# A change to a kernel

A Trainium2 kernel in raw Bass. Each change is traced through the code before it is run; then its result is given, and at the end why.

## The inputs

From the reference program:

~~~python
kernel_name = 'mk_recurrent_d1_jaxref_r8_1667d9'
~~~

The reference program's inputs, by name, type and shape:

~~~text
L0_attn_hidden_states: float32 [2, 1024, 256]
L0_attn_in_proj_w: float32 [1344, 256]
L0_attn_conv_w: float32 [768, 4]
L0_attn_conv_b: float32 [768]
L0_attn_dt_bias: float32 [64]
L0_attn_A_log: float32 [64]
L0_attn_D: float32 [64]
L0_attn_norm_w: float32 [512]
L0_attn_out_proj_w: float32 [256, 512]
L0_ffn_router_w: float32 [256, 8]
L0_ffn_gate_w: float32 [8, 256, 512]
L0_ffn_up_w: float32 [8, 256, 512]
L0_ffn_down_w: float32 [8, 512, 256]
~~~

## The kernel

This version passes the check below. Parts that the changes do not touch are left out, as marked.

~~~python
from contextlib import ExitStack
import concourse.bass as bass
import numpy as np
from concourse import mybir
FP32 = mybir.dt.float32
I32 = mybir.dt.int32
U32 = mybir.dt.uint32
ALU = mybir.AluOpType
ACT = mybir.ActivationFunctionType
AX = mybir.AxisListType
P = 128
BATCH, SEQ, DM = 2, 1024, 256
DIN, HEADS, HD, NST, KC = 512, 64, 8, 128, 4
EXPERTS, DFF = 8, 512
EPS = 1e-5
TOK = BATCH * SEQ
TILES = TOK // P
TB = SEQ // P
GT = 4
GROUPS = TILES // GT
GW = GT * P
QB = TB // GT
DK = DM // P
HB = DIN // P
XB = HB + 2
LEVELS = 7
SUF, NEXT = LEVELS - 1, LEVELS
SLOTS = NEXT + 1
XSLOTS = SUF + 1
KF = DFF // P
NT = TILES + EXPERTS - 1
WE = DK * DFF * 2 + KF * DM
RW = HEADS + EXPERTS
XW = DM + 2
OW = DM + 1
ZW = OW + DM
FXN = 4
RING_A, RING_D = 3, 5
C_ID, C_SUM, C_ONE, C_TRI, C_SHIFT = 0, 1, SLOTS + 1, SLOTS + 2, SLOTS + 3
C_MASK = C_SHIFT + 1
C_REACH = C_MASK + LEVELS - 1
N_CONST = C_REACH + 4
V_BIAS, V_ALOG, V_D = 0, HEADS, 2 * HEADS
# ... lines 44 to 58 left out
def log1p_coefficients():
    cheb = np.polynomial.chebyshev.Chebyshev.interpolate(
        lambda u: np.log1p(u) / u, LOG1P_DEGREE, domain=[0, 1])
    power = cheb.convert(kind=np.polynomial.Polynomial, domain=[-1, 1], window=[-1, 1])
    return [float(c) for c in power(np.polynomial.Polynomial([0.5, 1.0])).coef]
BLOCKS = HB + XB
CUT = [0, 2, 5, 8]
CHUNKS = {"rank": (1, 0), "conv": (0, 1), "flush": (0, 0), "pair": (3, 0), "head": (1, 1), "norm": (0, 0),
          "mid": (0, 5), "turn": (2, 0), "tail": (1, 0)}
ORDER = [*range(HB, BLOCKS), *range(HB)]
# ... lines 69 to 87 left out
def schedule():
    first = [("conv", 0, i) for i in ORDER]
    steps = first[:3] + [("rank", 0, 0)] + first[3:] + [("flush", 0, ORDER[-1]), ("pair", 0, 0), ("head", 0, 0),
                                                        ("turn", 0, 0)]
    for b in range(BATCH):
        steps += steps_of(b * TB, b == BATCH - 1)
    out, place, a, d = [], {}, 3 * GROUPS, 0
    for kind, t, i in steps:
        place[kind, t, i] = (a, d)
        out.append((kind, t, i, a, d))
        a, d = a + CHUNKS[kind][0], d + CHUNKS[kind][1]
    return out, place, a, d
def mixer_moe_kernel(nc, x_in, w_main, w_dr, conv_c, head_v, norm_c, w_out, w_gate, w_up, w_down,
                     consts, out):
    STEPS, AT, A_END, D_END = schedule()
    FIRST = STEPS.index(("pair", 0, 0, *AT["pair", 0, 0]))
    A_P1 = 3 * GROUPS
    COEF = log1p_coefficients()
    x_dram = x_in.rearrange("(t p) d -> p t d", p=P)
    xs_dram = nc.dram_tensor("x_by_expert", [NT * P, XW], FP32).ap()
    z_dram = nc.dram_tensor("final_rows", [TOK + 2, DM], FP32).ap()
    o_dram = nc.dram_tensor("mixer_rows", [TOK + 2, ZW], FP32).ap()
    xs_tiles = xs_dram.rearrange("(t p) d -> p t d", p=P)
    o_tiles = o_dram[0:TOK, :].rearrange("(t p) d -> p t d", p=P)
    with ExitStack() as ctx:
        def sb(name, cols, dt=FP32):
            return ctx.enter_context(nc.sbuf_tensor(name, [P, cols], dt))
        def sem(name):
            return ctx.enter_context(nc.semaphore(name))
        CONST = sb("CONST", N_CONST * P)[:, :].rearrange("p (m t) -> p m t", m=N_CONST)
        W_MAIN = sb("W_MAIN", DK * 2 * (DIN + P))[:, :].rearrange("p (k n) -> p k n", k=DK)
        W_DR = sb("W_DR", DK * RW)[:, :].rearrange("p (k n) -> p k n", k=DK)
        CONVC = sb("CONVC", XB * 5)[:, :].rearrange("p (b j) -> p b j", j=5)
        HEADV = sb("HEADV", 3 * HEADS)
        DPART = sb("DPART", 1)
        NORMC = sb("NORMC", HB)
        W_OUT = sb("W_OUT", HB * DM)[:, :].rearrange("p (b n) -> p b n", b=HB)
        DT = sb("DT", TILES * HEADS)
        DA = sb("DA", TILES * HEADS)
        PROB = sb("PROB", TILES)
        POS = sb("POS", TILES, U32)
        EXPERT_OF = sb("EXPERT_OF", NT + 1, I32)
        MHALF = sb("MHALF", TILES)
        EA = sb("EA", HEADS)
        ZERO = sb("ZERO", XW)[:, :]
        ARENA_COLS = 41740
        ARENA = sb("ARENA", ARENA_COLS)
        EARLY = 4
        WEXP_FLAT = ARENA[:, FXN * XW:FXN * XW + EXPERTS * WE]
        WEXP = WEXP_FLAT.rearrange("p (e c) -> p e c", e=EXPERTS)
        place = [0]
        def part(cols):
            at = place[0]
            place[0] += cols
            assert place[0] <= ARENA_COLS, place[0]
            return ARENA[:, at:at + cols]
        XNT = part(DK * TOK).rearrange("p (k t) -> p k t", k=DK)
        HIST = part(XB * (KC - 1)).rearrange("p (b j) -> p b j", b=XB)
        CARRY = part(XB * (KC - 1)).rearrange("p (b j) -> p b j", b=XB)
        CTERM = part(XB * (KC - 1)).rearrange("p (b j) -> p b j", b=XB)
        XBC, GATE = [], []
        for _ in range(2):
            XBC.append(part(XB * GW).rearrange("p (b t) -> p b t", b=XB))
            GATE.append(part(HB * GW).rearrange("p (b t) -> p b t", b=HB))
            if len(GATE) == 1:
                part(max(0, FXN * XW + EARLY * WE - place[0]))
        conv_end = place[0]
        XS = [part(XSLOTS * DIN).rearrange("p (l c) -> p l c", l=XSLOTS) for _ in range(2)]
        E = part(SLOTS * P).rearrange("p (l c h) -> p l c h", l=SLOTS, c=2)
        ETOT = [part(P).rearrange("p (c h) -> p c h", c=2) for _ in range(2)]
        E2 = [part(XSLOTS * HEADS).rearrange("p (l h) -> p l h", l=XSLOTS) for _ in range(2)]
        GM = [part((LEVELS - 1) * P).rearrange("p (l t) -> p l t", l=LEVELS - 1) for _ in range(2)]
        GD = [part(2) for _ in range(2)]
        GJUNK = part(2 * P)
        W0 = [part(P) for _ in range(2)]
        W1 = [part(P) for _ in range(2)]
        ET = [part(DIN) for _ in range(2)]
        ETN = [part(P) for _ in range(2)]
        ETS = [part(P) for _ in range(2)]
        SPW, SPP = part(2 * HEADS), part(2 * HEADS)
        DAR = [part(4 * HEADS).rearrange("p (c r h) -> p c r h", c=2, r=2) for _ in range(2)]
        Y = [part(DIN).rearrange("p (b t) -> p b t", b=HB) for _ in range(2)]
        PR = part(DIN // 2)
        HG = [part(DIN).rearrange("p (b t) -> p b t", b=HB) for _ in range(2)]
        SQ = [part(DIN).rearrange("p (b t) -> p b t", b=HB) for _ in range(2)]
        S = part(DIN)
        S1 = part(DIN)
        BT = [part(P) for _ in range(2)]
        XT = [part(DIN) for _ in range(2)]
        O = [part(OW) for _ in range(2)]
        ZERO1 = part(XW)
        place[0] = conv_end
        X = part(TILES * XW).rearrange("p (t d) -> p t d", d=XW)
        XN = X
        XNS = [part(GT * DM).rearrange("p (c d) -> p c d", c=GT) for _ in range(2)]
        XTS = [part(GT * DM).rearrange("p (c k t) -> p c k t", c=GT, k=DK) for _ in range(2)]
        STATS = part(TILES * 6).rearrange("p (t s) -> p t s", t=TILES)
        MV = part(TILES * 2).rearrange("p (t s) -> p t s", t=TILES)
        VE = part(TILES)
        RS = part(TILES)
        DTR = part(TILES * RW)
        TE = TILES * EXPERTS
        SIG, R1, R2, HOT, RANK, TOTS = (part(TE) for _ in range(6))
        CUM = [part(TE), part(TE)]
        IOTA, IOTAF = part(EXPERTS), part(EXPERTS)
        IOTAT, IOTATF = part(NT * EXPERTS), part(NT * EXPERTS)
        FIRST_OF = part(TILES)
        CNTI, CNTS = part(EXPERTS).bitcast(I32), part(EXPERTS).bitcast(I32)
        CNTF, BASE128 = part(EXPERTS), part(EXPERTS)
        ENDS = [part(EXPERTS), part(EXPERTS)]
        LE = part(NT * EXPERTS)
        EXF = part(NT)
        POSF = part(TILES)
        IOTAK = part(TILES)
        place[0] = 0
        FX = [part(XW) for _ in range(FXN)]
        place[0] = FXN * XW + EXPERTS * WE
        FXT = [part(DM).rearrange("p (k t) -> p k t", k=DK) for _ in range(2)]
        FT = [part(DFF) for _ in range(2)]
        FG = [part(DFF) for _ in range(2)]
        FH = [part(DFF) for _ in range(2)]
        FHT = [part(DFF).rearrange("p (k t) -> p k t", k=KF) for _ in range(2)]
        TZ = [part(DM) for _ in range(2)]
        FY = [part(DM) for _ in range(2)]
        TOKENS = part(NT).bitcast(U32)
        ZG = [part(ZW) for _ in range(FXN)]
        RV = [part(1) for _ in range(FXN)]
        RN = [part(1) for _ in range(FXN)]
        GATED = [part(DM) for _ in range(2)]
        PROD = [part(DM) for _ in range(2)]
        BANKS = [ctx.enter_context(nc.psum_tensor(f"BANK{i}", [P, 512], FP32)) for i in range(RING_A + RING_D)]
        BA, BD = BANKS[:RING_A], BANKS[RING_A:]
        def sems(names):
            return [sem(n) for n in names.split()]
        a_written, a_moved, d_written, d_moved = sems("a_written a_moved d_written d_moved")
# ... lines 223 to 233 left out
        e2_ready, x_scaled, s1_ready, y0_ready = sems("e2_ready x_scaled s1_ready y0_ready")
        gd_ready, w0_ready, w1_ready, hg_ready, sq_made, p_chain, y_chain = sems(
            "gd_ready w0_ready w1_ready hg_ready sq_made p_chain y_chain")
# ... lines 237 to 247 left out
        def ident():
            return CONST[:, C_ID, :]
        def odd(ap, lev):
            m = 1 << lev
            if len(ap.shape) == 2:
                return ap.rearrange("p (q o m) -> p q o m", o=2, m=m)[:, :, 1, :]
            return ap.rearrange("p b (q o m) -> p b q o m", o=2, m=m)[:, :, :, 1, :]
        BX, BG, BU, BH = ([BANKS[i], BANKS[4 + i]] for i in range(4))
        Z_CHUNKS = (LEVELS - 1) // 2
        OFF, NEW = Z_CHUNKS, Z_CHUNKS + 1
        def bank_of_a(n):
            return BA[n % RING_A]
        def bank_of_d(n):
            return BD[n % RING_D]
        def a_of(kind, t, j=0):
            return AT[kind, t, 0][0] + j + 1
        def d_of(kind, t, j=0):
            return AT[kind, t, 0][1] + j + 1
        def conv_of(q, i):
            return AT["conv", q, i][1] + 1
        def before(q, i):
            n = ORDER.index(i)
            return None if n == 0 or (q > 0 and n in CUT) else ORDER[n - 1]
        def nth_acc(q, i):
            return q * XB + i - HB + 1
        def nth_tanh(q, i):
            return q * BLOCKS + ORDER.index(i) + 1
        def cols_of(t):
            return slice((t % GT) * P, (t % GT + 1) * P)
        def heads_of(ap, t, n=1):
            return ap[:, t * HEADS:(t + n) * HEADS]
        def load_expert(e):
            signal = expert_loaded[e]
            nc.sync.dma_start(WEXP[:, e, 0:DK * DFF].rearrange("p (k n) -> p k n", k=DK),
                            w_gate[e].rearrange("(k p) n -> p k n", p=P)).then_inc(signal, 16)
            nc.sync.dma_start(WEXP[:, e, DK * DFF:2 * DK * DFF].rearrange("p (k n) -> p k n", k=DK),
                            w_up[e].rearrange("(k p) n -> p k n", p=P)).then_inc(signal, 16)
            nc.sync.dma_start(WEXP[:, e, 2 * DK * DFF:].rearrange("p (k n) -> p k n", k=KF),
                            w_down[e].rearrange("(k p) n -> p k n", p=P)).then_inc(signal, 16)
        @block.sync
        def _(sp):
# ... lines 289 to 295 left out
            sp.dma_start(CONST[:, C_SUM:, :], consts_dram[:, C_SUM:, :]).then_inc(consts_in, 16)
            sp.dma_start(HEADV[:, :], head_v[0:1, :].to_broadcast([P, 3 * HEADS])).then_inc(consts_in, 16)
            for r in range(2):
                sp.dma_start(DPART[r * HEADS:(r + 1) * HEADS, :],
                             head_v[:, V_D:V_D + HEADS].rearrange("o h -> h o")).then_inc(consts_in, 16)
            sp.dma_start(CONVC, conv_c.rearrange("p (b j) -> p b j", j=KC + 1)).then_inc(consts_in, 16)
            sp.dma_start(NORMC[:, :], norm_c).then_inc(consts_in, 16)
# ... lines 303 to 305 left out
            for par, unused in enumerate((ZERO, ZERO1)):
                n = (NT + 1 - par) // 2
                sp.dma_start(xs_tiles[:, par::2, :], unused.unsqueeze(1).to_broadcast([P, n, XW])).then_inc(slots_zeroed, 16)
            sp.dma_start(o_dram[0:TOK, OW:ZW], x_in).then_inc(rows_made, 16)
            sp.dma_start(o_dram[TOK:TOK + 2, 0:OW], ZERO[0:2, 0:OW]).then_inc(rows_made, 16)
            sp.dma_start(o_dram[TOK:TOK + 2, OW:ZW], ZERO[0:2, 0:DM]).then_inc(rows_made, 16)
            for t in range(TILES):
                sp.wait_ge(a_moved, a_of("tail", t))
                sp.dma_start(o_tiles[:, t:t + 1, 0:OW], O[t % 2].unsqueeze(1)).then_inc(o_stored[t % 2], 16)
                if t == TB + GT:
                    sp.wait_ge(hg_ready, TB + GT)
                    sp.wait_ge(scattered, 16 * TILES)
                    for k in range(FXN):
                        sp.dma_start(FX[k].unsqueeze(1), xs_tiles[:, k:k + 1, :]).then_inc(fx_loaded[k], 16)
                    for e in range(EARLY):
                        load_expert(e)
# ... lines 322 to 325 left out
            def load_x(k, slot):
                sp.wait_ge(fh_ready, k - (FXN - 1))
                sp.dma_start(FX[slot].unsqueeze(1), xs_tiles[:, bass.ds(k, 1), :]).then_inc(fx_loaded[slot], 16)
            with sp.Fori(1, NT // FXN) as i:
                for slot in range(FXN):
# ... lines 331 to 340 left out
        def _(pool):
# ... lines 342 to 349 left out
                           channel_multiplier=0)
            nc.gpsimd.iota(IOTAK.bitcast(I32), pattern=[[P, TILES]], base=0, channel_multiplier=1)
            nc.gpsimd.iota(IOTAT.bitcast(I32).rearrange("p (t e) -> p t e", e=EXPERTS),
                           pattern=[[1, NT], [0, EXPERTS]], base=0, channel_multiplier=0).then_inc(iota_made, 1)
            pool.wait_ge(iota_made, 1)
            for g in range(GROUPS):
                pool.wait_ge(var_ready, g + 1)
                nc.gpsimd.tensor_tensor(out=RS[:, g * GT:(g + 1) * GT], in0=VE[:, g * GT:(g + 1) * GT],
                                        in1=MHALF[:, 0:GT], op=ALU.pow).then_inc(rstd_ready, 1)
            pool.wait_ge(routed, 1)
            pool.wait_ge(slots_zeroed, 32)
            pool.wait_ge(xn_kept, GROUPS)
            for t in range(TILES):
                pool.indirect_dma_start(
                    out=xs_dram, out_offset=bass.IndirectOffsetOnAxis(ap=POS[:, t:t + 1], axis=0),
                    in_=XN[:, t, :], in_offset=None).then_inc(scattered, 16)
            pool.wait_ge(scattered, 16 * TILES)
            pool.wait_ge(da_ready, 1)
            def sources(t):
                par = t % 2
                if t > 1:
                    pool.wait_ge(x_scaled, (t - 1) * XSLOTS)
                pool.wait_ge(a_moved, a_of("pair", t - par, 1))
                nc.gpsimd.tensor_tensor(
                    out=E2[par], in0=E[:, 0:XSLOTS, par, :],
                    in1=heads_of(DT, t).unsqueeze(1).to_broadcast([P, XSLOTS, HEADS]), op=ALU.mult).then_inc(e2_ready, 1)
                pool.wait_ge(e2_ready, t + 1)
                pool.wait_ge(a_moved, a_of("head", t))
                for slot in range(XSLOTS):
                    if t > 1:
                        chunk = slot // 2 if slot < SUF else NEW
                        pool.wait_ge(d_moved, d_of("mid", t - 2, chunk))
                    nc.gpsimd.tensor_tensor(
                        out=XS[par][:, slot, :].rearrange("p (a h) -> p a h", a=HD),
                        in0=E2[par][:, slot, :].unsqueeze(1).to_broadcast([P, HD, HEADS]),
                        in1=XT[par].rearrange("p (a h) -> p a h", a=HD), op=ALU.mult).then_inc(x_scaled, 1)
            def pool_step(kind, t, i, a, d):
                par = t % 2
                if kind == "head" and t == 0:
                    sources(0)
                if kind == "mid":
                    q, u = t // GT, t % TB
                    pool.wait_ge(a_moved, a_of("turn", t, 1))
                    if t > 1:
                        pool.wait_ge(hg_ready, t - 1)
                    nc.gpsimd.tensor_tensor(
                        out=Y[par], in0=XBC[q % 2][:, 0:HB, cols_of(t)],
                        in1=ETS[par].unsqueeze(1).to_broadcast([P, HB, P]), op=ALU.mult).then_inc(y0_ready, 1)
                    if t > 0:
                        pool.wait_ge(d_moved, d_of("mid", t - 1, NEW))
                    if u == 0:
                        zero = ZERO[:, 0:DM].unsqueeze(1).to_broadcast([P, DIN // DM, DM])
                        nc.gpsimd.tensor_tensor(out=S1.rearrange("p (r d) -> p r d", d=DM), in0=zero, in1=zero,
                                                op=ALU.add).then_inc(s1_ready, 1)
                    else:
                        nc.gpsimd.tensor_tensor(
                            out=S1.rearrange("p (a h) -> p a h", a=HD), in0=S.rearrange("p (a h) -> p a h", a=HD),
                            in1=ETOT[t // 2 % 2][:, par, :].unsqueeze(1).to_broadcast([P, HD, HEADS]),
                            op=ALU.mult).then_inc(s1_ready, 1)
                    if t + 1 < TILES:
                        sources(t + 1)
            for s in STEPS[FIRST:]:
                pool_step(*s)
            for e in range(EXPERTS):
                pool.wait_ge(expert_loaded[e], 3 * 16)
                pool.sem_inc(experts_in, 1)
            for par in range(2):
                pool.wait_ge(o_stored[par], 16 * (TILES // 2))
            pool.wait_ge(rows_made, 16 * 3)
            def gather_rows(k):
                pool.wait_ge(token_kept, k + 1)
                if k >= FXN:
                    pool.wait_ge(z_made, k - FXN + 1)
                pool.indirect_dma_start(
                    out=ZG[k % FXN], out_offset=None, in_=o_dram,
                    in_offset=bass.IndirectOffsetOnAxis(ap=TOKENS[:, k:k + 1], axis=0)).then_inc(zg_loaded[k % FXN], 16)
            def inverse_norm(k):
                pool.wait_ge(rn_var, k + 1)
                nc.gpsimd.tensor_tensor(out=RN[k % FXN], in0=RV[k % FXN], in1=MHALF[:, 0:1],
                                        op=ALU.pow).then_inc(rn_ready, 1)
            def scatter_z(k):
                pool.wait_ge(z_made, k + 1)
                pool.indirect_dma_start(
                    out=z_dram, out_offset=bass.IndirectOffsetOnAxis(ap=TOKENS[:, k:k + 1], axis=0),
                    in_=FY[k % 2], in_offset=None).then_inc(z_scattered[k % 2], 16)
# ... lines 435 to 442 left out
        def _(act):
            for g in range(GROUPS):
                par = g % 2
                for h in range(2):
# ... lines 447 to 449 left out
                    for c in range(2):
                        at = g * GW + (2 * h + c) * P
                        ins = nc.scalar.activation(
                            XNT[:, :, at:at + P],
                            BA[h][:, c * DM:(c + 1) * DM].rearrange("p (k t) -> p k t", k=DK), ACT.Copy)
                    ins.then_inc(a_moved, 1)
                nc.scalar.activation(XN[:, g * GT:(g + 1) * GT, 0:DM], XNS[par], ACT.Copy).then_inc(xn_kept, 1)
                act.wait_ge(a_written, g * 3 + 3)
                nc.scalar.activation(DTR[:, g * GT * RW:(g + 1) * GT * RW], BA[2][:, 0:GT * RW],
                                     ACT.Copy).then_inc(a_moved, 1)
            act.wait_ge(consts_in, 16 * 7)
            nc.scalar.activation(EA[:, :], HEADV[:, V_ALOG:V_ALOG + HEADS], ACT.Exp).then_inc(ea_ready, 1)
            act.wait_ge(a_moved, A_P1)
            act.wait_ge(ea_ready, 1)
            nc.scalar.activation(EA[:, :], EA[:, :], ACT.Copy, scale=-1.0).then_inc(ea_ready, 1)
            nc.scalar.activation(SIG.rearrange("p (t e) -> p t e", e=EXPERTS),
                                 DTR.rearrange("p (t c) -> p t c", c=RW)[:, :, HEADS:], ACT.Exp,
                                 scale=-1.0).then_inc(sig_ready, 1)
            def conv_tanh(q, i):
                blk, bank = i - HB, bank_of_d(AT["conv", q, i][1])
                act.wait_ge(taps_done, nth_acc(q, i))
                nc.scalar.activation(bank[:, :], XBC[q % 2][:, blk, :], ACT.Tanh).then_inc(tanh_done, 1)
            def act_step(kind, t, i, a, d):
                par = t % 2
                if kind == "conv":
                    q, blk, bank = t, i - HB, bank_of_d(d)
                    if i == ORDER[0] and q > 1:
                        act.wait_ge(hg_ready, (q - 1) * GT)
                    prev = before(q, i)
                    if i < HB and prev is not None and prev >= HB:
                        conv_tanh(q, prev)
                    act.wait_ge(d_written, d + 1)
                    if i < HB:
                        nc.scalar.activation(GATE[q % 2][:, i, :], bank[:, :], ACT.Tanh, scale=0.5).then_inc(tanh_done, 1)
                    else:
                        ins = nc.scalar.activation(XBC[q % 2][:, blk, :], bank[:, :], ACT.Identity,
                                                   scale=CONVC[:, blk, KC - 1:KC], bias=CONVC[:, blk, KC:KC + 1])
                        if q % QB == 0:
                            ins = nc.scalar.activation(HIST[:, blk, :], bank[:, GW - (KC - 1):GW], ACT.Copy)
                        ins.then_inc(acc_made, 1)
                        if prev is not None:
                            conv_tanh(q, prev)
                if kind == "flush" and i >= HB:
                    conv_tanh(t, i)
                if kind == "pair":
                    if t > 0:
                        act.wait_ge(e2_ready, t)
                        act.wait_ge(w1_ready, t)
                    for j in range(2):
                        act.wait_ge(a_written, a + j + 1)
                        nc.scalar.activation(E[:, 4 * j:4 * j + 4, :, :],
                                             bank_of_a(a + j)[:, :].rearrange("p (l c h) -> p l c h", c=2, h=HEADS),
                                             ACT.Exp).then_inc(a_moved, 1)
                    act.wait_ge(a_written, a + 3)
                    if t > 3:
                        act.wait_ge(s1_ready, t - 2)
                    nc.scalar.activation(ETOT[t // 2 % 2], bank_of_a(a + 2)[:, 0:P].rearrange("p (c h) -> p c h", c=2),
                                         ACT.Exp).then_inc(a_moved, 1)
                if kind == "head":
                    if t > 1:
                        act.wait_ge(x_scaled, (t - 1) * XSLOTS)
                    act.wait_ge(a_written, a + 1)
                    nc.scalar.activation(XT[par], bank_of_a(a)[:, :], ACT.Copy).then_inc(a_moved, 1)
                    act.wait_ge(gd_ready, 2 * t + 2)
                    if t > 1:
                        act.wait_ge(a_moved, a_of("turn", t - 2, 1))
                    nc.scalar.activation(W0[par].rearrange("p (r h) -> p r h", r=2),
                                         heads_of(DT, t).unsqueeze(1).to_broadcast([P, 2, HEADS]), ACT.Copy,
                                         scale=GD[par][:, 0:1]).then_inc(w0_ready, 1)
                if kind == "turn":
                    if t > 1:
                        act.wait_ge(hg_ready, t - 1)
                    act.wait_ge(a_written, a + 1)
                    nc.scalar.activation(ET[par], bank_of_a(a)[:, :], ACT.Exp).then_inc(a_moved, 1)
                    act.wait_ge(a_written, a + 2)
                    bank = bank_of_a(a + 1)
                    nc.scalar.activation(BT[par], bank[:, 0:P], ACT.Copy)
                    nc.scalar.activation(ETN[par], bank[:, P:2 * P], ACT.Copy)
                    nc.scalar.activation(ETS[par], bank[:, 2 * P:3 * P], ACT.Identity,
                                         bias=DPART[:, 0:1]).then_inc(a_moved, 1)
                if kind == "norm":
                    act.wait_ge(hg_ready, t + 1)
                    if t > 1:
                        act.wait_ge(a_moved, a_of("tail", t - 2))
                    nc.scalar.activation(SQ[par], HG[par], ACT.Square).then_inc(sq_made, 1)
                if kind == "tail":
                    act.wait_ge(a_written, a + 1)
                    if t > 1:
                        act.wait_ge(o_stored[par], 16 * (t // 2))
                    nc.scalar.activation(O[par], bank_of_a(a)[:, 0:OW], ACT.Copy).then_inc(a_moved, 1)
            act.wait_ge(taps_halved, 1)
            for s in STEPS[:3]:
                act_step(*s)
            act.wait_ge(v_ready, 1)
            nc.scalar.activation(DA[:, :], DT[:, :], ACT.Abs).then_inc(abs_ready, 1)
            act.wait_ge(abs_ready, 1)
            nc.scalar.activation(DA[:, :], DA[:, :], ACT.Exp, scale=-1.0).then_inc(u_ready, 1)
            for blk in range(HB):
                ins = nc.scalar.activation(W_OUT[:, blk, :], W_OUT[:, blk, :], ACT.Copy, scale=NORMC[:, blk:blk + 1])
            ins.then_inc(w_out_scaled, 1)
            for s in STEPS[3:]:
                act_step(*s)
            def gate(k, par):
                act.wait_ge(fg_full, k + 1)
                nc.scalar.activation(FT[par], BG[par][:, :], ACT.Tanh, scale=0.5)
                nc.scalar.activation(FG[par], BG[par][:, :], ACT.Copy).then_inc(ft_ready, 1)
            def turned(k, par):
                act.wait_ge(fxt_full, k + 1)
                nc.scalar.activation(FXT[par], BX[par][:, 0:DM].rearrange("p (k t) -> p k t", k=DK),
                                     ACT.Copy).then_inc(fxt_ready, 1)
            def hidden(k, par):
                act.wait_ge(fht_full, k + 1)
                nc.scalar.activation(FHT[par], BH[par][:, :].rearrange("p (k t) -> p k t", k=KF),
                                     ACT.Copy).then_inc(fht_ready, 1)
            def output(k, par):
                act.wait_ge(fy_full, k + 1)
                nc.scalar.activation(TZ[par], BX[par][:, DM:2 * DM], ACT.Tanh, scale=0.5).then_inc(tz_ready, 1)
            turned(0, 0)
            gate(0, 0)
# ... lines 569 to 586 left out
        def _(pe):
            pe.wait_ge(ident_in, 16 * 2)
            for g in range(GROUPS):
                par = g % 2
                pe.wait_ge(xn_ready, g + 1)
                for h in range(2):
                    if g > 0:
                        pe.wait_ge(a_moved, g * 3 + h - 2)
                    for c in range(2):
                        for k in range(DK):
                            ins = nc.tensor.transpose(BA[h][:, c * DM + k * P:c * DM + (k + 1) * P],
                                                      XNS[par][:, 2 * h + c, k * P:(k + 1) * P], ident())
                    ins.then_inc(a_written, 1)
                pe.wait_ge(a_moved, g * 3 + 2)
                for c in range(GT):
                    for k in range(DK):
# ... lines 603 to 605 left out
            def bank_a(n):
                pe.wait_ge(a_moved, n - RING_A + 1)
                return bank_of_a(n)
            def bank_d(n):
                if n >= RING_D:
                    pe.wait_ge(d_moved, n - RING_D + 1)
                return bank_of_d(n)
            def pe_step(kind, t, i, a, d):
# ... lines 614 to 627 left out
                if kind == "pair":
# ... lines 629 to 636 left out
                    nc.tensor.matmul(bank_a(a + 2)[:, 0:P], lhsT=CONST[:, C_ONE, :], rhs=da, start=True,
                                     stop=True).then_inc(a_written, 1)
                if kind == "head":
                    pe.wait_ge(d_moved, conv_of(q, BLOCKS - 1))
                    bank = bank_d(d)
                    nc.tensor.matmul(bank[:, 0:P], lhsT=XBC[q % 2][:, HB, cols_of(t)],
                                     rhs=XBC[q % 2][:, HB + 1, cols_of(t)], start=True, stop=True).then_inc(d_written, 1)
                    bank = bank_a(a)
                    for blk in range(HB):
                        ins = nc.tensor.transpose(bank[:, blk * P:(blk + 1) * P], XBC[q % 2][:, blk, cols_of(t)], ident())
                    ins.then_inc(a_written, 1)
                if kind == "turn":
                    bank = bank_a(a)
                    nc.tensor.matmul(bank[:, :], lhsT=DAR[t // 2 % 2][:, par, :, :].rearrange("p r h -> p (r h)"),
                                     rhs=CONST[:, C_REACH:C_REACH + 4, :].rearrange("p m t -> p (m t)"),
                                     start=True, stop=True).then_inc(a_written, 1)
                    bank = bank_a(a + 1)
                    nc.tensor.transpose(bank[:, 0:P], XBC[q % 2][:, HB, cols_of(t)], ident())
                    pe.wait_ge(w1_ready, t + 1)
                    nc.tensor.transpose(bank[:, P:2 * P], W1[par], ident())
                    pe.wait_ge(w0_ready, t + 1)
                    nc.tensor.transpose(bank[:, 2 * P:3 * P], W0[par], ident()).then_inc(a_written, 1)
                if kind == "mid":
                    for lev in range(1, LEVELS):
                        if lev % 2 == 1:
                            bank = bank_d(d + lev // 2)
                        pe.wait_ge(x_scaled, t * XSLOTS + lev)
                        for blk in range(HB):
                            at = ((lev - 1) % 2) * HB * 64 + blk * 64
                            ins = nc.tensor.matmul(bank[:, at:at + 64], lhsT=XS[par][:, lev - 1, blk * P:(blk + 1) * P],
                                                   rhs=odd(GM[par][:, lev - 1, :], lev), start=True, stop=True)
                        if lev % 2 == 0:
                            ins.then_inc(d_written, 1)
                    bank = bank_d(d + OFF)
                    state = S1 if u == 0 else S
                    if u == 0:
                        pe.wait_ge(s1_ready, t + 1)
                    else:
                        pe.wait_ge(d_moved, d_of("mid", t - 1, NEW))
                    for blk in range(HB):
                        ins = nc.tensor.matmul(bank[:, blk * P:(blk + 1) * P], lhsT=state[:, blk * P:(blk + 1) * P],
                                               rhs=XBC[q % 2][:, HB + 1, cols_of(t)], start=True, stop=True)
                    ins.then_inc(d_written, 1)
                    bank = bank_d(d + NEW)
                    pe.wait_ge(x_scaled, (t + 1) * XSLOTS)
                    pe.wait_ge(a_moved, a_of("turn", t, 1))
                    nc.tensor.matmul(bank[:, :], lhsT=BT[par], rhs=XS[par][:, SUF, :], start=True,
                                     stop=True).then_inc(d_written, 1)
# ... lines 685 to 701 left out
            for s in STEPS[3:]:
                pe_step(*s)
            pe.wait_ge(a_moved, A_END)
            pe.wait_ge(d_moved, D_END)
            def turn(k, par, slot, loads):
                pe.wait_ge(fx_loaded[slot], loads)
                pe.wait_ge(fy_ready, k + 1)
                for j in range(DK):
                    ins = nc.tensor.transpose(BX[par][:, j * P:(j + 1) * P], FX[slot][:, j * P:(j + 1) * P], ident())
                ins.then_inc(fxt_full, 1)
            def gate_up(k, par):
                e = pe.value_load(EXPERT_OF[0:1, bass.ds(k, 1)], min_val=0, max_val=EXPERTS - 1)
                pe.wait_ge(experts_in, e + 1)
                pe.wait_ge(fxt_ready, k + 1)
                for at, bank, full in ((0, BG[par], fg_full), (DK * DFF, BU[par], fu_full)):
                    for j in range(DK):
                        ins = nc.tensor.matmul(bank[:, :], lhsT=FXT[par][:, j, :],
                                               rhs=WEXP_FLAT[:, bass.ds(e * WE + (at + j * DFF), DFF)],
                                               start=(j == 0), stop=(j == DK - 1))
                    ins.then_inc(full, 1)
            def hidden(k, par):
                pe.wait_ge(fh_ready, k + 1)
                for j in range(KF):
                    ins = nc.tensor.transpose(BH[par][:, j * P:(j + 1) * P], FH[par][:, j * P:(j + 1) * P], ident())
                ins.then_inc(fht_full, 1)
            def down(k, par):
                e = pe.value_load(EXPERT_OF[0:1, bass.ds(k, 1)], min_val=0, max_val=EXPERTS - 1)
                pe.wait_ge(fht_ready, k + 1)
                for j in range(KF):
                    ins = nc.tensor.matmul(BX[par][:, DM:2 * DM], lhsT=FHT[par][:, j, :],
                                           rhs=WEXP_FLAT[:, bass.ds(e * WE + (2 * DK * DFF + j * DM), DM)],
                                           start=(j == 0), stop=(j == KF - 1))
                ins.then_inc(fy_full, 1)
# ... lines 735 to 755 left out
        def _(dve):
            chain = [0]
            def link(ins):
                chain[0] += 1
                ins.then_inc(dve_chain, 1)
                dve.wait_ge(dve_chain, chain[0])
            def tt(out, a, b, op):
                return nc.vector.tensor_tensor(out=out, in0=a, in1=b, op=op)
# ... lines 764 to 788 left out
            def by_expert(ap):
                return ap.rearrange("p (t e) -> p t e", e=EXPERTS)
            def over_tiles(ap):
                return ap.unsqueeze(1).to_broadcast([P, TILES, EXPERTS])
            def over_experts(ap):
                return ap.unsqueeze(2).to_broadcast([P, TILES, EXPERTS])
            dve.wait_ge(consts_in, 16 * 7)
            nc.vector.tensor_scalar(CONVC, CONVC, 0.5, None, ALU.mult).then_inc(taps_halved, 1)
            dve.wait_ge(iota_made, 1)
            nc.vector.tensor_copy(XN[:, :, DM:DM + 1], IOTAK.bitcast(I32).unsqueeze(2))
# ... lines 799 to 808 left out
            tt(by_expert(HOT), over_tiles(IOTAF), over_experts(FIRST_OF), ALU.is_equal).then_inc(hot_ready, 1)
            dve.wait_ge(a_moved, A_P1)
            by_head = DTR.rearrange("p (t c) -> p t c", c=RW)[:, :, 0:HEADS]
            tt(DT[:, :].rearrange("p (t h) -> p t h", h=HEADS), by_head,
               HEADV[:, V_BIAS:V_BIAS + HEADS].unsqueeze(1).to_broadcast([P, TILES, HEADS]), ALU.add).then_inc(v_ready, 1)
            rank = AT["rank", 0, 0][0]
            dve.wait_ge(a_written, rank + 1)
            nc.vector.tensor_copy(RANK, bank_of_a(rank)[:, 0:TE])
            nc.vector.tensor_copy(TOTS, bank_of_a(rank)[:, TE:2 * TE])
            nc.vector.tensor_copy(CUM[0], bank_of_a(rank)[:, TE:2 * TE]).then_inc(a_moved, 1)
            dve.wait_ge(a_moved, rank + 1)
            src, step = 0, 1
            while step < TILES:
# ... lines 822 to 848 left out
            def softplus(t, k):
# ... lines 850 to 866 left out
                else:
                    twice = [P, 2, 2, HEADS]
                    tt(DAR[t // 2 % 2], dt.rearrange("p (c h) -> p c h", c=2).unsqueeze(2).to_broadcast(twice),
                       EA[:, :].unsqueeze(1).unsqueeze(1).to_broadcast(twice), ALU.mult).then_inc(da_ready, 1)
                    return
                ins.then_inc(sp_chain, 1 if k < SOFTPLUS - 2 else 2)
            SOFTPLUS = LOG1P_DEGREE + 4
            def first_softplus(n):
                if n == 0:
                    dve.wait_ge(u_ready, 1)
                    dve.wait_ge(ea_ready, 2)
                for k in range(FIRST_SP * n, min(FIRST_SP * (n + 1), 2 * SOFTPLUS)):
                    softplus(k // SOFTPLUS * 2, k % SOFTPLUS)
            FIRST_SP = 4
            def carry(q):
                for j in range(KC - 1):
                    n = KC - 1 - j
                    w = CONVC[:, :, j:j + 1].to_broadcast([P, XB, n])
                    to = CARRY if j == 0 else CTERM[:, :, 0:n]
                    if j > 1:
                        dve.wait_ge(carry_chain, q // QB * 5 + 2 * j - 1)
                    tt(to, HIST[:, :, j:], w, ALU.mult).then_inc(carry_chain, 1)
                    if j > 0:
                        dve.wait_ge(carry_chain, q // QB * 5 + 2 * j)
                        tt(CARRY[:, :, 0:n], CARRY[:, :, 0:n], to, ALU.add).then_inc(carry_chain, 1)
# ... lines 892 to 909 left out
            def conv_silu(q, i):
                bank = bank_of_d(AT["conv", q, i][1])
                dve.wait_ge(tanh_done, nth_tanh(q, i))
                if i < HB:
                    half, other, to = GATE[q % 2][:, i, :], bank[:, :], GATE[q % 2][:, i, :]
                else:
                    half, other, to = bank[:, :], XBC[q % 2][:, i - HB, :], XBC[q % 2][:, i - HB, :]
                nc.vector.scalar_tensor_tensor(out=to, in0=half, scalar=1.0, in1=other,
                                               op0=ALU.add, op1=ALU.mult).then_inc(d_moved, 1)
            def dve_step(kind, t, i, a, d):
                par, q = t % 2, t // GT
                if kind == "conv":
                    if t % QB and i == HB:
                        dve.wait_ge(acc_made, nth_acc(t - 1, BLOCKS - 1))
                        carry(t)
                    if i >= HB:
                        taps(t, i, d)
                    prev = before(t, i)
                    if prev is not None:
                        conv_silu(t, prev)
                if kind == "flush":
                    conv_silu(t, i)
                if kind == "head":
                    dve.wait_ge(d_written, d + 1)
                    bank = bank_of_d(d)
                    if t > 1:
                        dve.wait_ge(w0_ready, t - 1)
                    for j, m in enumerate((C_ID, C_SHIFT)):
                        nc.vector.tensor_tensor_reduce(
                            out=GJUNK[:, j * P:(j + 1) * P], in0=bank[:, 0:P], in1=CONST[:, m, :], scale=1.0, scalar=0.0,
                            op0=ALU.mult, op1=ALU.add, accum_out=GD[par][:, j:j + 1]).then_inc(gd_ready, 1)
                    tt(GM[par], bank[:, 0:P].unsqueeze(1).to_broadcast([P, LEVELS - 1, P]),
                       CONST[:, C_MASK:C_MASK + LEVELS - 1, :], ALU.mult).then_inc(d_moved, 1)
                    dve.wait_ge(gd_ready, (t + 1) * 2)
                    dve.wait_ge(a_moved, a_of("pair", t - par, 1))
                    nc.vector.scalar_tensor_tensor(
                        out=W1[par].rearrange("p (r h) -> p r h", r=2),
                        in0=E[:, NEXT, par, :].unsqueeze(1).to_broadcast([P, 2, HEADS]), scalar=GD[par][:, 1:2],
                        in1=heads_of(DT, t).unsqueeze(1).to_broadcast([P, 2, HEADS]),
                        op0=ALU.mult, op1=ALU.mult).then_inc(w1_ready, 1)
                if kind == "mid":
                    dve.wait_ge(a_moved, a_of("turn", t, 1))
                    def z_of(lev):
                        at = ((lev - 1) % 2) * HB * 64
                        return bank_of_d(d + (lev - 1) // 2)[:, at:at + HB * 64].rearrange("p (b n) -> p b n", b=HB)
                    def scale(lev):
                        if lev == 0:
                            pairs = XBC[q % 2][:, 0:HB, cols_of(t)].rearrange("p b (q o) -> p b q o", o=2)[:, :, :, 0]
                            decay = ETN[par].rearrange("p (q o) -> p q o", o=2)[:, :, 0]
                            tt(PR.rearrange("p (b q) -> p b q", b=HB), pairs,
                               decay.unsqueeze(1).to_broadcast([P, HB, 64]), ALU.mult).then_inc(p_chain, 1)
                            return
                        if lev % 2 == 1:
                            dve.wait_ge(d_written, d + lev // 2 + 1)
                        z = z_of(lev)
                        tt(z, z, ET[par][:, (lev - 1) * 64:lev * 64].unsqueeze(1).to_broadcast([P, HB, 64]),
                           ALU.mult).then_inc(p_chain, 1)
                    def add(lev):
                        dve.wait_ge(p_chain, t * P_TILE + lev + 1)
                        if lev == 0:
                            dve.wait_ge(y0_ready, t + 1)
                        elif lev % 2 == 1:
                            dve.wait_ge(y_chain, t * Y_TILE + lev // 2 + 1)
                        if lev > 2 and lev % 2 == 1:
                            dve.wait_ge(d_moved, d + lev // 2)
                        m = 1 << lev
                        y = odd(Y[par], lev)
                        of = PR.rearrange("p (b n) -> p b n", b=HB) if lev == 0 else z_of(lev)
                        ins = tt(y, y, of.rearrange("p b (q m) -> p b q m", m=m), ALU.add)
                        if lev % 2 == 0 and lev > 0:
                            ins.then_inc(d_moved, 1)
                            dve.wait_ge(d_moved, d + lev // 2)
                        else:
                            ins.then_inc(y_chain, 1)
# ... lines 984 to 988 left out
                    P_TILE, Y_TILE = LEVELS + 1, (LEVELS + 1) // 2
# ... lines 990 to 998 left out
                    tt(z, z, ET[par][:, (LEVELS - 1) * 64:].unsqueeze(1).to_broadcast([P, HB, P]),
                       ALU.mult).then_inc(p_chain, 1)
                    add(LEVELS - 1)
                    dve.wait_ge(p_chain, (t + 1) * P_TILE)
                    tt(Y[par], Y[par], z, ALU.add).then_inc(d_moved, 1)
                    dve.wait_ge(d_written, d + NEW + 1)
                    dve.wait_ge(s1_ready, t + 1)
                    tt(S, bank_of_d(d + NEW)[:, :], S1, ALU.add).then_inc(d_moved, 1)
                    dve.wait_ge(d_moved, d + NEW)
                    dve.wait_ge(d_moved, conv_of(q, HB - 1))
                    if t > 1:
                        dve.wait_ge(a_moved, a_of("tail", t - 2))
                        dve.wait_ge(sq_made, t - 1)
                    tt(HG[par], Y[par], GATE[q % 2][:, :, cols_of(t)], ALU.mult).then_inc(hg_ready, 1)
            for n, s in enumerate(STEPS):
                dve_step(*s)
# ... lines 1015 to 1017 left out
            def expert_half(k, par, slot):
                dve.wait_ge(ft_ready, k + 1)
                nc.vector.scalar_tensor_tensor(out=FG[par], in0=FT[par], scalar=1.0, in1=FG[par],
                                               op0=ALU.add, op1=ALU.mult).then_inc(fa_ready, 1)
                nc.vector.tensor_copy(TOKENS[:, k:k + 1], FX[slot][:, DM:DM + 1]).then_inc(token_kept, 1)
                dve.wait_ge(fu_full, k + 1)
                dve.wait_ge(fa_ready, k + 1)
                nc.vector.scalar_tensor_tensor(out=FH[par], in0=BU[par][:, :], scalar=FX[slot][:, DM + 1:XW], in1=FG[par],
                                               op0=ALU.mult, op1=ALU.mult).then_inc(fh_ready, 1)
            def row_variance(k):
                dve.wait_ge(zg_loaded[k % FXN], 16 * (k // FXN + 1))
                nc.vector.tensor_scalar(RV[k % FXN], ZG[k % FXN][:, DM:OW], 16 * 0.25 / DIN, 16 * EPS,
                                        ALU.mult, ALU.add).then_inc(rn_var, 1)
            def expert_output(k, par):
                slot = k % FXN
                dve.wait_ge(tz_ready, k + 1)
                nc.vector.scalar_tensor_tensor(out=GATED[par], in0=TZ[par], scalar=1.0, in1=BX[par][:, DM:2 * DM],
                                               op0=ALU.add, op1=ALU.mult).then_inc(fy_ready, 1)
                dve.wait_ge(rn_ready, k + 1)
                dve.wait_ge(fy_ready, k + 5)
                nc.vector.scalar_tensor_tensor(out=PROD[par], in0=ZG[slot][:, 0:DM], scalar=RN[slot], in1=GATED[par],
                                               op0=ALU.mult, op1=ALU.mult).then_inc(prod_made, 1)
                if k > 1:
                    dve.wait_ge(z_scattered[par], 16 * (k // 2))
# ... lines 1042 to 1050 left out
def kernel(**inputs):
    import concourse.bacc as bacc
    from concourse.bass_utils import run_bass_kernel_spmd
    def get(name):
        return np.ascontiguousarray(inputs[name])
    def by_p(a):
        return a.reshape(HEADS, HD, *a.shape[1:]).swapaxes(0, 1).reshape(a.shape)
# ... lines 1058 to 1076 left out
    args = [nc.dram_tensor(f"in_{n}", a.shape, FP32, kind="ExternalInput").ap() for n, a in arrays.items()]
    out = nc.dram_tensor("out_0_dram", [TOK, DM], FP32, kind="ExternalOutput").ap()
# ... lines 1079 to 1082 left out
~~~

## The check

Each version is built for the chip and then run in the instruction-level simulator with its race detector on. The run must end, and the outputs must be finite and agree with the reference within bounds. A version can fail by a data race, a semaphore race, a deadlock, NaN or inf, wrong values, a read of memory that it has not written, or a refusal by the build. The simulator fills memory that was never written with NaN and refuses most reads of bytes that still belong to an earlier tile. The race detector takes semaphore waits and drains, with what follows from them, as order. Queue order serves between TensorE's matmuls and transposes, except in the row-tile case below; on another engine it does not order a compute instruction's write after an earlier compute instruction's read, whatever the distance. It also counts as data races, when nothing orders them, two engines on one PSUM bank and 32-partition quadrant, reads included; two matmuls from different row tiles of one tiling mode into one bank and quadrant; and two Pool instructions in which different Q7 cores both read or both write the same 16 partitions, the cores being counted from each operand's start partition. A wait on an engine's compute instruction covers its earlier compute instructions. Most reads of SBUF or PSUM bytes last written under another tensor's name are refused, padding included.

## Change 1, to the kernel above

~~~diff
--- before.py
+++ after.py
@@ -155,7 +155,7 @@
         XS = [part(XSLOTS * DIN).rearrange("p (l c) -> p l c", l=XSLOTS) for _ in range(2)]
         E = part(SLOTS * P).rearrange("p (l c h) -> p l c h", l=SLOTS, c=2)
         ETOT = [part(P).rearrange("p (c h) -> p c h", c=2) for _ in range(2)]
-        E2 = [part(XSLOTS * HEADS).rearrange("p (l h) -> p l h", l=XSLOTS) for _ in range(2)]
+        E2 = [part(SLOTS * HEADS).rearrange("p (l h) -> p l h", l=SLOTS) for _ in range(2)]
         GM = [part((LEVELS - 1) * P).rearrange("p (l t) -> p l t", l=LEVELS - 1) for _ in range(2)]
         GD = [part(2) for _ in range(2)]
         GJUNK = part(2 * P)
@@ -365,14 +365,17 @@
                     in_=XN[:, t, :], in_offset=None).then_inc(scattered, 16)
             pool.wait_ge(scattered, 16 * TILES)
             pool.wait_ge(da_ready, 1)
-            def sources(t):
+            def decays(t):
                 par = t % 2
                 if t > 1:
                     pool.wait_ge(x_scaled, (t - 1) * XSLOTS)
+                    pool.wait_ge(w1_ready, t - 1)
                 pool.wait_ge(a_moved, a_of("pair", t - par, 1))
                 nc.gpsimd.tensor_tensor(
-                    out=E2[par], in0=E[:, 0:XSLOTS, par, :],
-                    in1=heads_of(DT, t).unsqueeze(1).to_broadcast([P, XSLOTS, HEADS]), op=ALU.mult).then_inc(e2_ready, 1)
+                    out=E2[par], in0=E[:, :, par, :],
+                    in1=heads_of(DT, t).unsqueeze(1).to_broadcast([P, SLOTS, HEADS]), op=ALU.mult).then_inc(e2_ready, 1)
+            def sources(t):
+                par = t % 2
                 pool.wait_ge(e2_ready, t + 1)
                 pool.wait_ge(a_moved, a_of("head", t))
                 for slot in range(XSLOTS):
@@ -385,8 +388,10 @@
                         in1=XT[par].rearrange("p (a h) -> p a h", a=HD), op=ALU.mult).then_inc(x_scaled, 1)
             def pool_step(kind, t, i, a, d):
                 par = t % 2
-                if kind == "head" and t == 0:
-                    sources(0)
+                if kind == "head":
+                    decays(t)
+                    if t == 0:
+                        sources(0)
                 if kind == "mid":
                     q, u = t // GT, t % TB
                     pool.wait_ge(a_moved, a_of("turn", t, 1))
@@ -494,7 +499,6 @@
                 if kind == "pair":
                     if t > 0:
                         act.wait_ge(e2_ready, t)
-                        act.wait_ge(w1_ready, t)
                     for j in range(2):
                         act.wait_ge(a_written, a + j + 1)
                         nc.scalar.activation(E[:, 4 * j:4 * j + 4, :, :],
@@ -517,6 +521,12 @@
                                          heads_of(DT, t).unsqueeze(1).to_broadcast([P, 2, HEADS]), ACT.Copy,
                                          scale=GD[par][:, 0:1]).then_inc(w0_ready, 1)
                 if kind == "turn":
+                    act.wait_ge(e2_ready, t + 1)
+                    if t > 1:
+                        act.wait_ge(a_moved, a_of("turn", t - 2, 1))
+                    nc.scalar.activation(W1[par].rearrange("p (r h) -> p r h", r=2),
+                                         E2[par][:, NEXT, :].unsqueeze(1).to_broadcast([P, 2, HEADS]), ACT.Copy,
+                                         scale=GD[par][:, 1:2]).then_inc(w1_ready, 1)
                     if t > 1:
                         act.wait_ge(hg_ready, t - 1)
                     act.wait_ge(a_written, a + 1)
@@ -934,19 +944,13 @@
                     bank = bank_of_d(d)
                     if t > 1:
                         dve.wait_ge(w0_ready, t - 1)
+                        dve.wait_ge(w1_ready, t - 1)
                     for j, m in enumerate((C_ID, C_SHIFT)):
                         nc.vector.tensor_tensor_reduce(
                             out=GJUNK[:, j * P:(j + 1) * P], in0=bank[:, 0:P], in1=CONST[:, m, :], scale=1.0, scalar=0.0,
                             op0=ALU.mult, op1=ALU.add, accum_out=GD[par][:, j:j + 1]).then_inc(gd_ready, 1)
                     tt(GM[par], bank[:, 0:P].unsqueeze(1).to_broadcast([P, LEVELS - 1, P]),
                        CONST[:, C_MASK:C_MASK + LEVELS - 1, :], ALU.mult).then_inc(d_moved, 1)
-                    dve.wait_ge(gd_ready, (t + 1) * 2)
-                    dve.wait_ge(a_moved, a_of("pair", t - par, 1))
-                    nc.vector.scalar_tensor_tensor(
-                        out=W1[par].rearrange("p (r h) -> p r h", r=2),
-                        in0=E[:, NEXT, par, :].unsqueeze(1).to_broadcast([P, 2, HEADS]), scalar=GD[par][:, 1:2],
-                        in1=heads_of(DT, t).unsqueeze(1).to_broadcast([P, 2, HEADS]),
-                        op0=ALU.mult, op1=ALU.mult).then_inc(w1_ready, 1)
                 if kind == "mid":
                     dve.wait_ge(a_moved, a_of("turn", t, 1))
                     def z_of(lev):
~~~

### Trace

1. Hunks, in order.
 - E2: each of two buffers goes from 7×64 to 8×64 columns; everything after it in the mixer layout moves up 128 columns.
 - Pool: `sources` is split. `decays(t)` makes E2 with all 8 slots and gains `pool.wait_ge(w1_ready, t - 1)`; `sources(t)` keeps the XS products.
 - Pool step: `decays(t)` runs at every "head"; `sources(t+1)` stays inside "mid" of t.
 - ACT "pair": the wait on w1_ready goes.
 - ACT "turn": new activation writes W1[par] from E2 slot NEXT, scaled by GD column 1, and increments w1_ready.
 - DVE "head": adds a wait on w1_ready t-1; drops the waits on gd_ready and on "pair", and the W1 instruction.

2. Space. LEVELS=7, so NEXT=7, SLOTS=8, XSLOTS=7. conv_end is 4150+5120 padded to 13320, plus 5120, which gives 18440. XS ends at 25608, E at 26632, ETOT at 26888, E2 now at 27912 (before 27784). The last buffer, ZERO1, ended at 38800 and now ends at 38928, below 41740. The other two layouts do not grow. Space holds.

3. Does the shift create a new alias hazard against the routing layout? X starts at 18440; DTR is 26824–27976, SIG through CUM run to 29000, ENDS end at 29448, LE, EXF, POSF and IOTAK end at 29687. GM is now 27912–29448, GD 29448–29452, GJUNK 29452–29708, and W0 starts at 29708.
 - GM and GJUNK are written in DVE "head" after `dve.wait_ge(d_written, d + 1)`. PE head first waits `d_moved, conv_of(q, BLOCKS - 1)`, a DVE increment. DVE routing work queued ahead of that increment is covered by it. Some of those lines (822–848) are left out.
 - E2 over DTR: Pool has passed da_ready (DVE) and waits on "pair" in a_moved, an ACT increment later than the SIG read.
 
 The bytes are reused in order.

4. The expert layout: FT 26120–27144 and FG 27144–28168 now lie over E2; FHT, TZ, FY and TOKENS lie over GM, GJUNK, W0, W1 and ET. PE waits `a_moved, A_END` and `d_moved, D_END` before its first expert transpose, and those writes follow PE results. Tile 15's W1 read precedes its turn's a_moved on ACT; its E2 reads by Pool precede PE's "mid" 15. Nothing is overwritten early.

5. Operands. E2[par] is [P,8,64], `E[:, :, par, :]` is [P,8,64], and the DT broadcast uses SLOTS. All are SBUF, so Pool may touch them. ACT's input is [P,64] broadcast to [P,2,64], with a [P,1] scale: the form used for W0. The product is E·DT·GD, only re-associated. Slot 7 of E is written by "pair" with j=1 (slots 4..7), and Pool waits exactly that chunk, `a_of("pair", t - par, 1)`. No unwritten read.

6. Is E2 safe against its new reader? For t=2 Pool waits x_scaled ≥ 7 (tile 0's products) and w1_ready ≥ 1 (W1 of tile 0). For t=15 it waits x_scaled ≥ 98 and w1_ready ≥ 14, that is tiles 0..13, including 13 with the same parity. ACT's read waits `e2_ready, t + 1`. Both directions are ordered.

7. E and the dropped w1_ready in "pair". DVE no longer reads E. Pair 2 waits e2_ready ≥ 2, so decays 0 and 1 have read both halves, NEXT included. That wait alone now suffices.

8. GD. ACT's W1 has no wait on gd_ready in "turn", but ACT "head" of the same t earlier waited `gd_ready, 2 * t + 2`, covering both reductions. Rewriting GD[par] at t=2 waits w0_ready ≥ 1 and w1_ready ≥ 1; at 15, 14 of each. Both readers are covered.

9. W1[par]. ACT waits `a_of("turn", t - 2, 1)`, which ACT increments after a_written for PE's transposes of that tile. PE reads after `w1_ready, t + 1`. Only ACT increments w1_ready now, so no count is met by different engines.

10. Was the removed gd_ready wait ordering GJUNK from head 0 to head 1? At t=1 DVE has no w0/w1 wait. Head 0's reductions release gd_ready 2, then W0 on ACT, then w0_ready 1, which PE's turn 0 waits for. The printed `steps` list puts turn 0 before all of steps_of, so PE head 1 comes later and DVE waits its d_written. For later tiles the chain holds provided PE issues turn t before head t+1.

11. The removed DVE wait on "pair" could have protected DAR in `softplus`, partly left out. DVE head waits PE's head matmul, which PE issues after pair t; a wait on an engine's compute instruction covers its earlier compute instructions. ACT's pair completion is still waited before "mid" through "turn". No printed line loses its order.

12. Deadlock. Mid t on Pool calls `sources(t + 1)`, which waits e2_ready t+2, supplied by decays(t+1) in step head t+1 on the same queue. If head t+1 followed mid t, Pool would block itself. steps_of is left out and its order is not guessed at as fact. The printed structure points to head first: only tile 0's pair, head and turn precede the loop, GM, XS and E2 are doubled, and the conv order finishes blocks through 9 at position 5 of 10, leaving the gates for the group's end, as an early next head needs.

13. With head t+1 before mid t before turn t+1: Pool at head 1 waits pair 0 only, then mid 0 waits turn 0. ACT turn 0 waits e2_ready 1 from head 0, whose Pool wait is pair 0. At t=8, ACT turn 8 waits e2_ready 9; Pool must pass mid 6, needing turn 6, and w1_ready 7 from turn 6, both earlier on ACT. At 15 the same pattern holds, with mid 14 taking decays 15. PE's turn waits on W1, whose ACT waits do not need that PE turn. No cycle.

14. Weighing. The printed lines close every data hazard. The riskiest new access is ACT's W1 read of E2 and GD, closed by `act.wait_ge(e2_ready, t + 1)`, the head's gd_ready wait, and the two `w1_ready, t - 1` waits. The one open risk is the hidden order of head t+1 against mid t, which would mean a hang. The forecast is a pass.

Verdict before the run: it passes the check (chance of passing: 85 in 100).

### Result

The version failed with a data race.

~~~text
RaceCondition: Single-core race (core 0)
READ(ARENA) without proper synchronization with prior op WRITE(ARENA) which is DVE instruction #156, but this READ is only synchronized with DVE instructions through #155.
Prior Instruction I-3983 : DVE TensorTensor out=[dt.float32@ARENA_set+27912:[[41740, 128], [1, 768]]] in=[dt.float32@BANK3_set:[[512, 128], [0, 6], [1, 128]], dt.float32@CONST_set+1536:[[2816, 128], [1, 768]]] op=AluOpType.mult  update:S[d_moved]++1
Current Instruction I-1740 :  PE Matmult wait:S[x_scaled]>=1 out=[dt.float32@BANK7_set:[[512, 128], [1, 64]]] in=[dt.float32@ARENA_set+27914:[[41740, 128], [4, 32], [1, 2]], dt.float32@ARENA_set+18440:[[41740, 128], [1, 128]]] start_tensor_calc=True stop_tensor_calc=True tile_size=(128, 128) tile_position=(0, 0) 
~~~

## Trying a fix

PE's first "mid" matmul reads `GM[0]` (ARENA from 27912, step 4 for the level-1 columns) having waited `x_scaled` 1. The unordered write is DVE #156, the head's GM product, which increments `d_moved`; PE is covered only through #155, the second reduction, via `gd_ready`, ACT's W0 and `w0_ready`. Before the change DVE wrote W1 after GM, so PE's `w1_ready` wait in "turn" covered GM too. Moving W1 to ACT cut that link, which step 11 of the trace missed. `bank_d` does not replace it: head 0 uses BANK3 and this chunk BANK7, four later, so its wait stops one count short of GM. PE must wait for the head's own `d_moved` count; putting GM before the reductions would free their bank too early.

~~~diff
--- before.py
+++ after.py
@@ -668,4 +668,5 @@
                     nc.tensor.transpose(bank[:, 2 * P:3 * P], W0[par], ident()).then_inc(a_written, 1)
                 if kind == "mid":
+                    pe.wait_ge(d_moved, d_of("head", t))
                     for lev in range(1, LEVELS):
                         if lev % 2 == 1:
~~~

GM carries the head's `d_moved` increment, so `d_of("head", t)` counts it and every earlier DVE chunk, for both GM buffers. DVE reaches it after PE's head matmul, already queued ahead of "mid", so the wait adds no cycle. The other printed PE reads in "mid" have waits of their own. No space or semaphore count changes. The remaining risk is a further order that W1 on DVE supplied to a left-out line; a pass is expected. Chance of passing: 86 in 100.

The patched version passed the check.

The run confirms that the wait restores the missing order and that the check finds no second fault behind it; the patched version was not run on a chip. It cures the fault. Every level's matmul reads `GM[par]`, so each needs the order that the wait gives, and W1 stays on ACT. The `XBC` operand of "mid" has its wait in "head", on `conv_of`. Two points of the try rest on `steps_of`, which is left out: that the chunk in BANK7 is four after the head's and not nine, which the reported race bears out, and that after tile 0 "head" t stands ahead of "mid" t, which the passing run bears out.

## Why change 1 failed

A wait on an engine's compute instruction covers that engine's earlier compute instructions, by the check's rule, and nothing that it issues later. The Trainium skill's big-picture page calls unsynchronised access to one memory by its parallel engines a real hazard, so a chip could read stale `GM` values.

The trace in hindsight. Step 11 went wrong. It asked what the removed DVE wait on "pair" had protected (step 10 did so for the one on gd_ready) and closed with "No printed line loses its order". It never asked what the removed DVE instruction's own increment had carried. Step 9 had the decisive fact, "Only ACT increments w1_ready now", and used it only to rule out mixed increments. Step 8 quoted `gd_ready, 2 * t + 2` without noting that GM comes after both reductions.

No step visited the read `rhs=odd(GM[par][:, lev - 1, :], lev)` in PE "mid". Listing the printed waits before it would have shown, before the run, none that is sure to order it: what the ring wait in `bank_d` counts hangs on the hidden step order. Step 14's "The printed lines close every data hazard" is therefore false. The patched version supplies that order by a printed wait, whatever the ring position. The space sums recount correctly.

To carry over. When an instruction that increments a semaphore is removed or moves to another engine, list the earlier reads and writes on its old queue that waiters on that semaphore were covered for, and find a remaining order for each one that conflicts with a later access.
